# A change to a kernel

A Trainium2 kernel in Tile for eight cores. Each change is traced through the code before it is run; then its result is given, and at the end why.

## The inputs

From the reference program:

~~~python
kernel_name = 'mk_perceiver_d1_seqx_r4_761e1c'
~~~

The reference program's inputs, by name, type and shape, before any split over the cores:

~~~text
x: bfloat16 [2, 256, 256]
ctx_1024: bfloat16 [2, 4096, 256]
L0_xattn_w_q: bfloat16 [256, 256]
L0_xattn_w_kv: bfloat16 [256, 32]
L0_xattn_w_concat: bfloat16 [256, 256]
L0_attn_W_qkv: bfloat16 [256, 3072]
L0_attn_b_qkv: bfloat16 [3072]
L0_attn_W_out: bfloat16 [1024, 256]
L0_attn_b_out: bfloat16 [256]
L0_ffn_gate_w: bfloat16 [16, 256]
L0_ffn_gate_bias: bfloat16 [16]
L0_ffn_Wg: bfloat16 [16, 128, 256]
L0_ffn_Wu: bfloat16 [16, 128, 256]
L0_ffn_Wd: bfloat16 [16, 256, 128]
L0_ffn_Ws_g: bfloat16 [256, 256]
L0_ffn_Ws_u: bfloat16 [256, 256]
L0_ffn_Ws_d: bfloat16 [256, 256]
~~~

## The kernel

This version passes the check below. Lines that stand in the diff are not repeated here, as marked.

~~~python
import concourse.bass as bass
import concourse.tile as tile
from concourse import mybir
from concourse.masks import make_identity
BF = mybir.dt.bfloat16
F32 = mybir.dt.float32
ACT = mybir.ActivationFunctionType
ALU = mybir.AluOpType
AX = mybir.AxisListType
ET = mybir.EngineType
ALL = [list(range(8))]
R8 = ("core_a", "core_b", "hbm")
R4 = ("core_b", "hbm")
def input_shard_spec():
    return {
        "x": ("core_a", R4, None),
        "ctx_1024": ("core_a", R4, None),
        "L0_ffn_Wg": (R8, None, None),
        "L0_ffn_Wu": (R8, None, None),
        "L0_ffn_Wd": (R8, None, None),
        "L0_ffn_Ws_g": (R8, None),
        "L0_ffn_Ws_u": (R8, None),
        "L0_ffn_Ws_d": (R8, None),
    }
VW = 17
WG, WU, WD, WSG, WSU, WSD, WTOT = 0, 512, 1024, 1536, 1600, 1664, 1728
def kernel(tc, ins, outs):
    nc = tc.nc
    V, S, G, T, SP = nc.vector, nc.scalar, nc.gpsimd, nc.tensor, nc.sync
    mm = T.matmul
    with (
        tc.sbuf_pool(name="c", bufs=1) as cp,
        tc.sbuf_pool(name="w", bufs=3) as wp,
        tc.psum_pool(name="ps", bufs=1) as pp,
        tc.manual_schedule(engines={ET.PE, ET.Activation, ET.DVE, ET.Pool, ET.SP}),
    ):
        def tl(shape, dt, name):
            return cp.tile(shape, dt, name=name)
        def bk(bank, name, dt=F32, n=1):
            return pp.tile([128, (512 if dt == F32 else 1024) * n], dt, offset=2048 * bank, name=name)
        x_in = tl([64, 256], BF, "x_in")
        ctx = tl([128, 8, 256], BF, "ctx")
        wq = tl([128, 2, 256], BF, "wq")
        wkv = tl([128, 2, 32], BF, "wkv")
        csrc = ins["ctx_1024"][0].rearrange("(p c) d -> p c d", c=8)
        SP.dma_start(out=x_in[:], in_=ins["x"][0])
        S.dma_start(out=ctx[:, 0:2, :], in_=csrc[:, 0:2, :])
        SP.dma_start(out=wkv[:], in_=ins["L0_xattn_w_kv"].rearrange("(c p) n -> p c n", p=128))
        S.dma_start(out=ctx[:, 2:4, :], in_=csrc[:, 2:4, :])
        SP.dma_start(out=wq[:], in_=ins["L0_xattn_w_q"].rearrange("(c p) n -> p c n", p=128))
        SP.dma_start(out=ctx[:, 4:8, :], in_=csrc[:, 4:8, :])
        wnat = tl([128, 3, 2, 256], BF, "wnat")
        wdn = tl([128, 2, 2, 128], BF, "wdn")
        wsn = tl([32, 3, 256], BF, "wsn")
        SP.dma_start(out=wnat[:, 0], in_=ins["L0_ffn_Wg"].rearrange("e i h -> i e h"))
        SP.dma_start(out=wnat[:, 1], in_=ins["L0_ffn_Wu"].rearrange("e i h -> i e h"))
        for e in range(2):
            SP.dma_start(out=wdn[:, e], in_=ins["L0_ffn_Wd"][e].rearrange("(c p) i -> p c i", p=128))
        for n, nm in enumerate(("g", "u", "d")):
            SP.dma_start(out=wsn[:, n], in_=ins["L0_ffn_Ws_" + nm][:, :])
        wqkv = tl([128, 2, 3072], BF, "wqkv")
        wqs = ins["L0_attn_W_qkv"].rearrange("(c p) n -> p c n", p=128)
        SP.dma_start(out=wqkv[:, :, 1024:2048], in_=wqs[:, :, 1024:2048])
        wc = tl([128, 2, 256], BF, "wc")
        for hf in range(2):
            SP.dma_start(out=wc[64 * hf:64 * hf + 64], in_=ins["L0_xattn_w_concat"][128 * hf:128 * hf + 128].rearrange("(t p) n -> p t n", t=2))
        wout = tl([128, 8, 256], BF, "wout")
        SP.dma_start(out=wout[:], in_=ins["L0_attn_W_out"].rearrange("(k p) n -> p k n", p=128))
        bq = tl([128, 8], BF, "bq")
        bv = tl([128, 8], BF, "bv")
        bo = tl([1, 256], BF, "bo")
        gw = tl([16, 256], BF, "gw")
        gb = tl([1, 16], BF, "gb")
        bqkv = ins["L0_attn_b_qkv"]
        with nc.allow_non_contiguous_dma(reason="small bias"):
            SP.dma_start(out=bq[:], in_=bqkv[0:1024].rearrange("(k p) -> p k", p=128))
            SP.dma_start(out=bv[:], in_=bqkv[2048:3072].rearrange("(k p) -> p k", p=128))
# ... lines 78 to 85 stand in the diff
        ident = tl([128, 128], BF, "ident")
        make_identity(nc, ident[:])
        G.memset(mhalf[:], -0.5)
        mask = tl([128, 4, 2], BF, "mask")
# ... lines 90 to 96 stand in the diff
        ones1 = tl([1, 64], BF, "ones1")
        G.memset(ones1[:], 1.0)
        vs = tl([128, 2, 16, 65], BF, "vs")
        G.memset(vs[:, :, :, 64:65], 1.0)
        idx = tl([64, 16], F32, "idx")
        G.iota(idx[:], pattern=[[1, 16]], base=0, channel_multiplier=0, allow_small_or_imprecise_dtypes=True)
        g8 = tl([64, 8], F32, "g8")
        G.memset(g8[:], -1e30)
        def pe_warm(dst, n):
            for _ in range(n):
                mm(dst, lhsT=zer[:, 0:128], rhs=zer[:, 0:dst.shape[-1]], start=True, stop=True, skip_group_check=True)
        wz = bk(4, "wz")
        pe_warm(wz[:, 0:512], 6)
        st = tl([64, 6], F32, "st")
        mv = tl([64, 2], F32, "mv")
        V.bn_stats(out=st[:], in_=x_in[:])
        V.bn_aggr(out=mv[:], in_=st[:])
        ve = tl([64, 1], F32, "ve")
        V.tensor_scalar(out=ve[:], in0=mv[:, 1:2], scalar1=1e-5, scalar2=None, op0=ALU.add)
        rs = tl([64, 1], F32, "rs")
        G.tensor_tensor(out=rs[:], in0=ve[:], in1=mhalf[0:64, 0:1], op=ALU.pow)
        xn = tl([64, 256], BF, "xn")
        V.tensor_scalar(out=xn[:], in0=x_in[:], scalar1=mv[:, 0:1], scalar2=rs[:], op0=ALU.subtract, op1=ALU.mult)
# ... lines 120 to 126 stand in the diff
                for c in range(2):
                    T.transpose(ps[:, (c * 2 + k) * 128:(c * 2 + k + 1) * 128], ctx[:, 2 * p + k, c * 128:(c + 1) * 128], ident[:])
            eng(ctxT[:, :, p * 256:(p + 1) * 256], ps[:, 0:512].rearrange("p (c k) -> p c k", c=2))
        def ctx_K(p, eng, bank):
            ps = bk(bank, f"kps{p}")
            for c in range(2):
                mm(ps[:, 0:256], lhsT=wk8[:, c].rearrange("p a b -> p (a b)"), rhs=ctxT[:, c, p * 256:(p + 1) * 256], start=(c == 0), stop=(c == 1))
            eng(K8[:, p * 256:(p + 1) * 256], ps[:, 0:256])
        vps_ = [None]
        def ctx_V(p):
            for ch in (2 * p, 2 * p + 1):
                for c in range(2):
                    mm(vps_[0][:, ch * 16:(ch + 1) * 16], lhsT=ctxT[:, c, ch * 128:(ch + 1) * 128], rhs=wkv[:, c, 16:32], start=(ch == 0 and c == 0), stop=(c == 1), skip_group_check=True)
        ctx_T(0, S.copy, 0)
        tps = bk(5, "tps1", BF)
        for c in range(2):
            T.transpose(tps[:, c * 64:(c + 1) * 64], xn[:, c * 128:(c + 1) * 128], ident[0:64, 0:64])
        xnT = tl([128, 2, 64], BF, "xnT")
        V.tensor_copy(xnT[:].rearrange("p c f -> p (c f)"), tps[:, 0:128])
        ctx_T(1, S.copy, 1)
        qps = bk(6, "qps")
        for hf in range(2):
            for c in range(2):
                mm(qps[:, hf * 64:(hf + 1) * 64], lhsT=wq[:, c, hf * 128:(hf + 1) * 128], rhs=xnT[:, c, :], start=(c == 0), stop=(c == 1))
        ctx_K(0, S.copy, 7)
        Qbd = tl([128, 2, 8, 64], BF, "Qbd")
        for hf in range(2):
            V.tensor_tensor(
                out=Qbd[:, hf],
# ... lines 156 to 172 stand in the diff
            if i >= NIT:
                return
            sps[i] = bk(2 * (i % 2), f"sps{i}", F32, 2)
            for u, (c, hf) in enumerate(units[i]):
                mm(sps[i][:, u * 512:(u + 1) * 512], lhsT=kt(c), rhs=Qbd[:, hf].rearrange("p a b -> p (a b)"), start=True, stop=True)
        def do_exp(i):
            Pt[i] = wp.tile([128, 1024], BF, name=f"P{i}", tag="P", bufs=4)
            S.activation(Pt[i][:], sps[i][:], ACT.Exp, scale=0.25)
        def do_PV(i):
            for u, (c, hf) in enumerate(units[i]):
                for rb in range(4):
                    j = hf * 4 + rb
                    mm(
                        ops_[0][:, j * VW:(j + 1) * VW], lhsT=Pt[i][:, (u * 4 + rb) * 128:(u * 4 + rb + 1) * 128], rhs=vt(c),
# ... lines 187 to 202 stand in the diff
        ops_[0] = bk(4, "ops")
        tb = [0]
        def pt(name, dt=BF):
            tb[0] ^= 1
            return bk(5 + tb[0], name, dt)
        bg = {}
        def at(i):
            def deco(f):
# ... lines 211 to 218 stand in the diff
                cc.wait_inc(cc.sems[0], n, acquire=[dst])
# ... lines 220 to 252 stand in the diff
            ps = pt(f"wps{m}")
            for e in range(2):
                for c in range(2):
# ... lines 256 to 266 stand in the diff
                for c in range(2):
                    k = n * 2 + c
                    T.transpose(ps[:, k * 32:(k + 1) * 32], wsn[:, n, c * 128:(c + 1) * 128], ident[0:32, 0:32])
            V.tensor_copy(wt[:, WSG:WSG + 192], ps[:, 0:192])
            gather(wall[:], wt[:], "w")
            for m, off in ((0, WSG), (1, WSU)):
# ... lines 273 to 287 stand in the diff
        wcc = tl([128, 2, 256], BF, "wcc")
        woutc = tl([128, 8, 256], BF, "woutc")
        boc = tl([1, 256], BF, "boc")
        wmean = tl([128, 10], F32, "wmean")
        bmean = tl([1, 1], F32, "bmean")
        @at(12)
        def _():
            V.tensor_scalar(out=xc[:], in0=x_in[:], scalar1=mv[:, 0:1], scalar2=None, op0=ALU.subtract)
            V.tensor_copy(xch[:], xc[:])
            V.tensor_tensor(out=xcl[:], in0=xc[:], in1=xch[:], op=ALU.subtract)
        @at(18)
        def _():
            V.reduce_sum(out=wmean[:, 0:2], in_=wc[:], axis=AX.X)
            V.tensor_scalar(out=wmean[:, 0:2], in0=wmean[:, 0:2], scalar1=1.0 / 256, scalar2=None, op0=ALU.mult)
            for t in range(2):
                V.tensor_scalar(out=wcc[:, t], in0=wc[:, t], scalar1=wmean[:, t:t + 1], scalar2=None, op0=ALU.subtract)
        def wo_mean(k4):
            V.reduce_sum(out=wmean[:, 2 + k4 * 4:6 + k4 * 4], in_=wout[:, 4 * k4:4 * k4 + 4], axis=AX.X)
            V.tensor_scalar(out=wmean[:, 2 + k4 * 4:6 + k4 * 4], in0=wmean[:, 2 + k4 * 4:6 + k4 * 4], scalar1=1.0 / 256, scalar2=None, op0=ALU.mult)
            for k in range(4 * k4, 4 * k4 + 4):
                V.tensor_scalar(out=woutc[:, k], in0=wout[:, k], scalar1=wmean[:, 2 + k:3 + k], scalar2=None, op0=ALU.subtract)
        at(19)(lambda: wo_mean(0))
        at(21)(lambda: wo_mean(1))
# ... lines 311 to 326 stand in the diff
            V.tensor_scalar(out=gwc[:], in0=gw[:], scalar1=gm1[:], scalar2=None, op0=ALU.subtract)
        @at(24)
        def _():
            acc[0] = bk(7, "acc")
            a = acc[0]
            for c in range(2):
                mm(a[:, c * 64:(c + 1) * 64], lhsT=xch[:, c * 128:(c + 1) * 128], rhs=ident[0:64, 0:64], start=(c == 0), stop=False, skip_group_check=True)
            for c in range(2):
                mm(a[:, c * 64:(c + 1) * 64], lhsT=xcl[:, c * 128:(c + 1) * 128], rhs=ident[0:64, 0:64], start=False, stop=False, skip_group_check=True)
            mm(a[0:64, 128:384], lhsT=ident[0:64, 0:64], rhs=x_in[:], start=False, stop=False, skip_group_check=True)
        def const_c(ks):
            for k in ks:
                for c in range(2):
                    mm(acc[0][:, c * 64:(c + 1) * 64], lhsT=woutc[:, k, c * 128:(c + 1) * 128], rhs=bv[:, k:k + 1].to_broadcast([128, 64]), start=False, stop=False, skip_group_check=True)
        def const_r(ks):
            for k in ks:
# ... lines 343 to 365 stand in the diff
            if i == 1:
                do_PV(0)
            if i >= 1:
                do_PV(i)
# ... lines 370 to 387 stand in the diff
        on = tl([128, 8, 16], BF, "on")
# ... lines 389 to 395 stand in the diff
            for t in range(2):
                mm(x1ps[:, c * 64:(c + 1) * 64], lhsT=wcc[:, t, c * 128:(c + 1) * 128], rhs=oT[:, t * 64:(t + 1) * 64], start=False, stop=(t == 1), skip_group_check=True)
        x1T = tl([128, 2, 64], BF, "x1T")
# ... lines 399 to 436 stand in the diff
                for j in range(4 * hf, 4 * hf + 4):
                    for hp in range(2):
                        mm(
                            gps[c][hp][:, j * 64:(j + 1) * 64],
                            lhsT=wkT[64 * hp:64 * hp + 64, j, c * 128:(c + 1) * 128],
                            rhs=QS[64 * hp:64 * hp + 64, j, :], start=True, stop=True, skip_group_check=True,
                        )
# ... lines 444 to 455 stand in the diff
                mm(vkp[:, kc_:kc_ + 1], lhsT=sqk[:, c, 2 * kc_:2 * kc_ + 2, :].rearrange("p r f -> p (r f)"), rhs=onesm[:, 0:1], start=(c == 0), stop=(c == 1), skip_group_check=True)
        vk = tl([128, 2], F32, "vk")
# ... lines 458 to 483 stand in the diff
                col = (jj % 4) * 65
                for par in range(2):
                    h = par * 8 + jj
                    pc = (h % 2) * 512 + (h // 2) * 64
                    for kc_ in range(2):
# ... lines 489 to 499 stand in the diff
                V.tensor_copy(o2T[:, 2 * aa:2 * aa + 2, :].rearrange("p a b -> p (a b)"), ps[:, 0:256])
            else:
                S.copy(o2T[:, 2 * aa:2 * aa + 2, :].rearrange("p a b -> p (a b)"), ps[:, 0:256])
        for aa in range(2):
            for J in range(2 * aa, 2 * aa + 2):
                for par in range(2):
                    for c in range(2):
# ... lines 507 to 533 stand in the diff
        V.scalar_tensor_tensor(out=sfc[:], in0=th[:], scalar=0.5, in1=gb5[:], op0=ALU.mult, op1=ALU.add)
        s4 = sfc[:].rearrange("p (g e) -> p g e", e=4)
        pr = tl([64, 4, 6], F32, "pr")
        V.tensor_tensor(out=pr[:, :, 0:2], in0=s4[:, :, 0:2], in1=s4[:, :, 2:4], op=ALU.add)
        V.tensor_tensor(out=pr[:, :, 2:5], in0=s4[:, :, 0:3], in1=s4[:, :, 1:4], op=ALU.add)
        V.tensor_tensor(out=pr[:, :, 5:6], in0=s4[:, :, 0:1], in1=s4[:, :, 3:4], op=ALU.add)
        sc = tl([64, 16], F32, "sc")
        V.tensor_scalar(out=sc[:], in0=th[:], scalar1=0.5, scalar2=0.5, op0=ALU.mult, op1=ALU.add)
        V.tensor_reduce(out=g8[:, 0:4], in_=pr[:], op=ALU.max, axis=AX.X)
        gm = tl([64, 8], F32, "gm")
        V.max(out=gm[:], in_=g8[:])
        pen = tl([64, 4], F32, "pen")
        V.tensor_scalar(out=pen[:], in0=g8[:, 0:4], scalar1=gm[:, 1:2], scalar2=-1e30, op0=ALU.is_lt, op1=ALU.mult)
        msk = tl([64, 16], F32, "msk")
        V.tensor_tensor(out=msk[:].rearrange("p (g e) -> p g e", e=4), in0=s4, in1=pen[:].rearrange("p (g o) -> p g o", o=1).to_broadcast([64, 4, 4]), op=ALU.add)
        em = tl([64, 8], F32, "em")
        V.max(out=em[:], in_=msk[:])
        cw = tl([64, 16], F32, "cw")
        sm = tl([64, 1], F32, "sm")
        V.scalar_tensor_tensor(out=cw[:], in0=msk[:], scalar=em[:, 3:4], in1=sc[:], op0=ALU.is_ge, op1=ALU.mult, accum_out=sm[:])
        V.tensor_scalar(out=sm[:], in0=sm[:], scalar1=1e-20, scalar2=None, op0=ALU.add)
        V.reciprocal(sm[:], sm[:])
        cwb = tl([64, 16], BF, "cwb")
        V.tensor_scalar(out=cwb[:], in0=cw[:], scalar1=sm[:], scalar2=2.5, op0=ALU.mult, op1=ALU.mult)
        sg = tl([128, 1152], BF, "sg")
# ... lines 559 to 565 stand in the diff
                    dst = (gq, uq)[m][e // 8][:, (e % 8) * 64:(e % 8 + 1) * 64]
                else:
                    dst = shp[:, m * 128 + (e - 16) * 64:m * 128 + (e - 15) * 64]
                for c in range(2):
                    o = off + (e % 2) * 256 + c * 128
                    lt = wall[:, e // 2, o:o + 128] if e < 16 else wsT[:, m, c, (e - 16) * 128:(e - 15) * 128]
                    mm(dst, lhsT=lt, rhs=x2T[:, c, :], start=(c == 0), stop=(c == 1))
        ORD = (0, 2, 1, 3)
        for q4 in ORD:
            for e in range(4 * q4, 4 * q4 + 4):
                proj(e)
            cs = slice(q4 * 256, (q4 + 1) * 256)
            ls = slice((q4 % 2) * 256, (q4 % 2 + 1) * 256)
            S.activation(sg[:, cs], gq[q4 // 2][:, ls], ACT.Silu)
            S.copy(uu[:, cs], uq[q4 // 2][:, ls])
        proj(16)
        proj(17)
# ... lines 583 to 594 stand in the diff
        r2p = tl([64, 1], F32, "r2p")
        G.tensor_scalar(out=r2p[:], in0=r2[:], scalar1=1.0, scalar2=None, op0=ALU.add)
        mr = tl([64, 1], F32, "mr")
# ... lines 598 to 604 stand in the diff
            if e < 16:
                rt = wall[:, e // 2, WD + (e % 2) * 256:WD + (e % 2) * 256 + 256]
            else:
                rt = wall[:, :, WSD + (e - 16) * 32:WSD + (e - 16) * 32 + 32]
            mm(yp[0:64, 0:256], lhsT=hh[:, e * 64:(e + 1) * 64], rhs=rt, start=(k == 0), stop=(k == 17))
            k += 1
        down(16)
        down(17)
        for q4 in ORD:
            cs = slice(q4 * 256, (q4 + 1) * 256)
            V.tensor_tensor(out=gu[:, cs], in0=sg[:, cs], in1=uu[:, cs], op=ALU.mult)
        for q4 in ORD:
            cs = slice(q4 * 256, (q4 + 1) * 256)
            V.tensor_tensor(out=hh[:, cs], in0=gu[:, cs], in1=cwp[q4 // 2][:, (q4 % 2) * 256:(q4 % 2 + 1) * 256], op=ALU.mult)
            for e in range(4 * q4, 4 * q4 + 4):
                down(e)
        x3 = tl([64, 256], BF, "x3")
        V.tensor_tensor(out=x3[:], in0=yp[0:64, 0:256], in1=x2s[:], op=ALU.add)
        fin = tl([64, 8, 256], BF, "fin")
        gather(fin[:], x3[:], "fin")
        SP.dma_start(out=outs[0].rearrange("b (r p) f -> p (b r) f", p=64), in_=fin[:])
~~~

## The check

Each version is built for the chip and then run in the instruction-level simulator with its race detector on. The run must end, and the outputs must be finite and agree with the reference within bounds. A version can fail by a data race, a semaphore race, a deadlock, NaN or inf, wrong values, a read of memory that it has not written, or a refusal by the build. The simulator fills memory that was never written with NaN and refuses most reads of bytes that still belong to an earlier tile. Tile gives a tile its slot at its first write; tiles of one tag take their slots in the order in which the code first writes them, while other ready work may be reordered; a deadlock over slots is found when the kernel is built. The race detector takes semaphore waits and drains, with what follows from them, as order. Queue order serves between TensorE's matmuls and transposes, except in the row-tile case below; on another engine it does not order a compute instruction's write after an earlier compute instruction's read, whatever the distance. It also counts as data races, when nothing orders them, two engines on one PSUM bank and 32-partition quadrant, reads included; two matmuls from different row tiles of one tiling mode into one bank and quadrant; and two Pool instructions in which different Q7 cores both read or both write the same 16 partitions, the cores being counted from each operand's start partition. A wait on an engine's compute instruction covers its earlier compute instructions. Most reads of SBUF or PSUM bytes last written under another tensor's name are refused, padding included.

## Change 1, to the kernel above

~~~diff
--- before.py
+++ after.py
@@ -78,8 +78,6 @@
         SP.dma_start(out=bo[:], in_=ins["L0_attn_b_out"].rearrange("(o n) -> o n", o=1))
         SP.dma_start(out=gw[:], in_=ins["L0_ffn_gate_w"][:, :])
         SP.dma_start(out=gb[:], in_=ins["L0_ffn_gate_bias"].rearrange("(o n) -> o n", o=1))
-        SP.dma_start(out=wqkv[:, :, 0:1024], in_=wqs[:, :, 0:1024])
-        SP.dma_start(out=wqkv[:, :, 2048:3072], in_=wqs[:, :, 2048:3072])
         zer = tl([128, 512], BF, "zer")
         V.memset(zer[:], 0.0)
         mhalf = tl([128, 64], F32, "mhalf")
@@ -90,7 +88,9 @@
         G.memset(mask[:], 1.0)
         G.affine_select(out=mask[:], in_=mask[:], compare_op=ALU.is_ge, fill=0.0, base=0, pattern=[[-16, 4], [-64, 2]], channel_multiplier=1)
         G.affine_select(out=mask[:], in_=mask[:], compare_op=ALU.is_ge, fill=0.0, base=15, pattern=[[16, 4], [64, 2]], channel_multiplier=-1)
-        pv = tl([128, 8, VW], BF, "pv")
+        pay = tl([128, 1024 + 8 * VW], BF, "pay")
+        K8 = pay[:, 0:1024]
+        pv = pay[:, 1024:].rearrange("p (c v) -> p c v", v=VW)
         G.memset(pv[:, :, 16:17], 1.0)
         onesm = tl([128, 128], BF, "onesm")
         G.memset(onesm[:], 1.0 / 256)
@@ -120,7 +120,6 @@
         wk8 = tl([128, 2, 8, 16], BF, "wk8")
         V.tensor_copy(wk8[:], wkv[:, :, 0:16].rearrange("p c (o d) -> p c o d", o=1).to_broadcast([128, 2, 8, 16]))
         ctxT = tl([128, 2, 1024], BF, "ctxT")
-        K8 = tl([128, 1024], BF, "K8")
         def ctx_T(p, eng, bank):
             ps = bk(bank, f"cps{p}", BF)
             for k in range(2):
@@ -156,17 +155,17 @@
                 in0=qps[:, hf * 64:(hf + 1) * 64].rearrange("p (o q) -> p o q", o=1).to_broadcast([128, 8, 64]),
                 in1=mask[:].rearrange("p a (b o) -> p (a b) o", o=1).to_broadcast([128, 8, 64]), op=ALU.mult,
             )
-        K8o = tl([128, 3, 1024], BF, "K8o")
-        pvo = tl([128, 3, 8 * VW], BF, "pvo")
+        ko = [tl([128, 512], BF, f"koa{j}") for j in range(3)], [tl([128, 512 + 8 * VW], BF, f"kob{j}") for j in range(3)]
+        order = [(0, c) for c in range(8)] + [(j, c) for j in (1, 2, 3) for c in range(4)] + [(j, c) for j in (1, 2, 3) for c in range(4, 8)]
         ops_ = [None]
         first = [True]
         NIT = 32
         def kt(i):
-            s, ch = divmod(i, 8)
-            return (K8[:] if s == 0 else K8o[:, s - 1])[:, ch * 128:(ch + 1) * 128]
+            s_, ch = order[i]
+            return K8[:, ch * 128:(ch + 1) * 128] if s_ == 0 else ko[ch // 4][s_ - 1][:, (ch % 4) * 128:(ch % 4 + 1) * 128]
         def vt(i):
-            s, ch = divmod(i, 8)
-            return pv[:, ch, :] if s == 0 else pvo[:, s - 1, ch * VW:(ch + 1) * VW]
+            s_, ch = order[i]
+            return pv[:, ch, :] if s_ == 0 else ko[1][s_ - 1][:, 512 + ch * VW:512 + (ch + 1) * VW]
         sps, Pt = {}, {}
         units = [[(0, 0), (1, 0)], [(0, 1), (1, 1)]] + [[(c, 0), (c, 1)] for c in range(2, NIT)]
         def do_S(i):
@@ -187,16 +186,16 @@
                         start=first[0], stop=(i == NIT - 1), skip_group_check=True,
                     )
                     first[0] = False
+        ctx_K(1, S.copy, 5)
         do_S(0)
         ctx_T(2, V.tensor_copy, 2)
         ctx_T(3, V.tensor_copy, 3)
-        ctx_K(1, S.copy, 5)
-        do_S(1)
         vps_[0] = bk(4, "vps_")
         ctx_V(0)
         ctx_V(1)
         ctx_K(2, V.tensor_copy, 6)
         ctx_K(3, V.tensor_copy, 7)
+        do_S(1)
         ctx_V(2)
         ctx_V(3)
         V.tensor_copy(pv[:, :, 0:16], vps_[0][:, 0:128].rearrange("p (k v) -> p k v", v=16))
@@ -211,8 +210,8 @@
                 bg.setdefault(i, []).append(f)
                 return f
             return deco
-        every_k = tl([16, 8, 1024], BF, "every_k")
-        every_v = tl([128, 8, 8 * VW], BF, "every_v")
+        every_a = tl([128, 8, 512], BF, "every_a")
+        every_b = tl([128, 8, 512 + 8 * VW], BF, "every_b")
         def gather(dst, src, nm):
             with tc.collective(replica_groups=ALL, shared_outs=[dst], sems=1) as cc:
                 n = cc.remote_dma_broadcast_einops(dst, src, remote_sem=cc.sems[0], repeat="R p f -> S p R f")
@@ -220,33 +219,22 @@
         slots = {}
         @at(0)
         def _():
-            gather(every_k[:], K8[0:16, :], "k")
-            gather(every_v[:], pv[:].rearrange("p a b -> p (a b)"), "v")
+            gather(every_a[:], pay[:, 0:512], "ka")
+            gather(every_b[:], pay[:, 512:], "kb")
+            G.dma_start(out=wqkv[:, :, 0:1024], in_=wqs[:, :, 0:1024])
+            G.dma_start(out=wqkv[:, :, 2048:3072], in_=wqs[:, :, 2048:3072])
         @at(1)
         def _():
             pid = V.partition_id()
             for j in range(3):
                 slots[j] = V.snap((pid // 4) * 4 + (pid + (j + 1)) % 4)
             slots["b"] = V.snap((pid // 4) * 4)
-        rep = tl([16, 8, 16], BF, "rep")
-        kc = tl([16, 3, 1024], BF, "kc")
-        @at(2)
-        def _():
-            V.tensor_copy(rep[:], ident[0:16, 0:16].rearrange("p (o d) -> p o d", o=1).to_broadcast([16, 8, 16]))
-        def rep_slot(j, half):
-            if half == 0:
-                V.tensor_copy(kc[:, j:j + 1, :], every_k[:, bass.ds(slots[j], 1), :])
-            ps = pt(f"rep{j}{half}", F32)
-            mm(ps[:], lhsT=rep[:].rearrange("p a b -> p (a b)"), rhs=kc[:, j, half * 512:(half + 1) * 512], start=True, stop=True)
-            V.tensor_copy(K8o[:, j, half * 512:(half + 1) * 512], ps[:])
-            if half == 0:
-                V.tensor_copy(pvo[:, j:j + 1, :], every_v[:, bass.ds(slots[j], 1), :])
-        at(4)(lambda: rep_slot(0, 0))
-        at(5)(lambda: rep_slot(0, 1))
-        at(8)(lambda: rep_slot(1, 0))
-        at(9)(lambda: rep_slot(1, 1))
-        at(16)(lambda: rep_slot(2, 0))
-        at(17)(lambda: rep_slot(2, 1))
+        def take(j, b):
+            ev = every_b if b else every_a
+            V.tensor_copy(ko[b][j][:].rearrange("p (o f) -> p o f", o=1), ev[:, bass.ds(slots[j], 1), :])
+        for j in range(3):
+            at(4)(lambda j=j: take(j, 0))
+            at(10)(lambda j=j: take(j, 1))
         wt = tl([128, WTOT], BF, "wt")
         wall = tl([128, 8, WTOT], BF, "wall")
         def wtr(m, off):
@@ -256,11 +244,11 @@
                     k = e * 2 + c
                     T.transpose(ps[:, k * 128:(k + 1) * 128], wnat[:, m, e, c * 128:(c + 1) * 128] if m < 2 else wdn[:, e, c, :], ident[:])
             V.tensor_copy(wt[:, off:off + 512], ps[:, 0:512])
-        at(6)(lambda: wtr(0, WG))
-        at(7)(lambda: wtr(1, WU))
-        at(10)(lambda: wtr(2, WD))
+        at(3)(lambda: wtr(0, WG))
+        at(5)(lambda: wtr(1, WU))
+        at(7)(lambda: wtr(2, WD))
         wsT = tl([128, 2, 2, 256], BF, "wsT")
-        @at(11)
+        @at(9)
         def _():
             ps = pt("wps3")
             for n in range(3):
@@ -273,15 +261,13 @@
                 for c in range(2):
                     G.tensor_copy(wsT[:, m, c, :].rearrange("p (r f) -> p r f", r=8), wall[:, :, off + c * 32:off + c * 32 + 32])
         wkT = tl([128, 8, 256], BF, "wkT")
-        def wk_tr(J):
-            ps = pt(f"wk{J}")
+        def wk_tr(J, bank):
+            ps = bk(bank, f"wk{J}", BF)
             for jj in range(2):
                 j = J * 2 + jj
                 for c in range(2):
                     T.transpose(ps[:, (jj * 2 + c) * 128:(jj * 2 + c + 1) * 128], wqkv[:, c, 1024 + j * 128:1024 + (j + 1) * 128], ident[:])
-            V.tensor_copy(wkT[:, 2 * J:2 * J + 2, :].rearrange("p a b -> p (a b)"), ps[:, 0:512])
-        for J in range(4):
-            at(20 + J)(lambda J=J: wk_tr(J))
+            S.activation(wkT[:, 2 * J:2 * J + 2, :].rearrange("p a b -> p (a b)"), ps[:, 0:512], ACT.Copy, scale=0.125)
         xc = tl([64, 256], F32, "xc")
         xch = tl([64, 256], BF, "xch")
         xcl = tl([64, 256], BF, "xcl")
@@ -311,16 +297,14 @@
         acc = [None]
         gwT = tl([128, 2, 16], F32, "gwT")
         gb5 = tl([64, 16], F32, "gb5")
-        bqf = tl([128, 8], F32, "bqf")
         ident32 = tl([64, 64], F32, "ident32")
         gwc = tl([16, 256], F32, "gwc")
         gm1 = tl([16, 1], F32, "gm1")
-        @at(23)
+        @at(20)
         def _():
             V.reduce_sum(out=bmean[:], in_=bo[:], axis=AX.X)
             V.tensor_scalar(out=bmean[:], in0=bmean[:], scalar1=1.0 / 256, scalar2=None, op0=ALU.mult)
             V.tensor_scalar(out=boc[:], in0=bo[:], scalar1=bmean[:], scalar2=None, op0=ALU.subtract)
-            V.tensor_copy(bqf[:], bq[:])
             V.tensor_copy(ident32[:], ident[0:64, 0:64])
             V.reduce_sum(out=gm1[:], in_=gw[:], axis=AX.X)
             V.tensor_scalar(out=gm1[:], in0=gm1[:], scalar1=1.0 / 256, scalar2=None, op0=ALU.mult)
@@ -343,23 +327,28 @@
                 mm(acc[0][:, 128:384], lhsT=bv[:, k:k + 1].to_broadcast([128, 128]), rhs=wout[:, k, :], start=False, stop=False, skip_group_check=True)
         at(25)(lambda: const_c((0, 1, 2, 3)))
         at(26)(lambda: const_c((4, 5, 6, 7)))
-        at(27)(lambda: const_r((0, 1)))
-        at(28)(lambda: const_r((2, 3)))
-        at(29)(lambda: const_r((4, 5)))
-        at(30)(lambda: const_r((6, 7)))
-        @at(29)
-        def _():
-            a = acc[0]
-            for c in range(2):
-                mm(a[:, c * 64:(c + 1) * 64], lhsT=boc[:, c * 128:(c + 1) * 128], rhs=ones1[:], start=False, stop=False, skip_group_check=True)
-            mm(a[0:64, 128:384], lhsT=ones1[:], rhs=bo[:], start=False, stop=False, skip_group_check=True)
+        @at(22)
+        def _():
             ps = pt("gwp", F32)
             for c in range(2):
                 T.transpose(ps[:, c * 16:(c + 1) * 16], gwc[:, c * 128:(c + 1) * 128], ident32[0:16, 0:16])
             mm(ps[0:64, 32:48], lhsT=ones1[:], rhs=gb[:], start=True, stop=True, skip_group_check=True)
-            V.tensor_copy(gwT[:].rearrange("p a b -> p (a b)"), ps[:, 0:32])
+            V.tensor_scalar(out=gwT[:].rearrange("p a b -> p (a b)"), in0=ps[:, 0:32], scalar1=0.5, scalar2=None, op0=ALU.mult)
             V.scalar_tensor_tensor(out=gb5[:], in0=idx[:], scalar=-2.0 ** -22, in1=ps[0:64, 32:48], op0=ALU.mult, op1=ALU.add)
             V.tensor_scalar(out=gb5[:], in0=gb5[:], scalar1=0.5, scalar2=None, op0=ALU.add)
+        x1ps_ = [None]
+        @at(28)
+        def _():
+            x1ps_[0] = bk(5, "x1ps")
+            for c in range(2):
+                mm(x1ps_[0][:, c * 64:(c + 1) * 64], lhsT=xch[:, c * 128:(c + 1) * 128], rhs=ident[0:64, 0:64], start=(c == 0), stop=False, skip_group_check=True)
+            a = acc[0]
+            for c in range(2):
+                mm(a[:, c * 64:(c + 1) * 64], lhsT=boc[:, c * 128:(c + 1) * 128], rhs=ones1[:], start=False, stop=False, skip_group_check=True)
+        epsr = tl([1, 64], F32, "epsr")
+        one_f = tl([1, 64], F32, "one_f")
+        G.memset(epsr[:], 256e-5)
+        G.memset(one_f[:], 1.0)
         for i in range(NIT):
             do_exp(i)
             do_S(i + 2)
@@ -370,18 +359,9 @@
             for f in bg.get(i, ()):
                 f()
         a = acc[0]
-        def warm(dst, n, w=256):
-            for _ in range(n):
-                mm(dst[:, 0:w], lhsT=zer[:, 0:128], rhs=zer[:, 0:w], start=True, stop=True, skip_group_check=True)
-        x1ps = bk(5, "x1ps")
-        for c in range(2):
-            mm(x1ps[:, c * 64:(c + 1) * 64], lhsT=xch[:, c * 128:(c + 1) * 128], rhs=ident[0:64, 0:64], start=(c == 0), stop=False, skip_group_check=True)
-        g00 = bk(0, "g00")
-        g01 = bk(1, "g01")
-        g10 = bk(2, "g10")
-        g11 = bk(3, "g11")
-        gps = [[g00, g01], [g10, g11]]
-        warm(g00, 6)
+        x1ps = x1ps_[0]
+        for J in range(2):
+            wk_tr(J, J)
         o3 = ops_[0][:, 0:8 * VW].rearrange("p (j v) -> p j v", v=VW)
         rden = tl([128, 8, 1], F32, "rden")
         V.reciprocal(rden[:], o3[:, :, 16:17])
@@ -389,7 +369,7 @@
         V.tensor_tensor(out=on[:], in0=o3[:, :, 0:16], in1=rden[:].to_broadcast([128, 8, 16]), op=ALU.mult)
         ps = bk(6, "otp", BF)
         T.transpose(ps[:, 0:128], on[:].rearrange("p a b -> p (a b)"), ident[:])
-        warm(g00, 3)
+        wk_tr(2, 2)
         oT = tl([128, 128], BF, "oT")
         V.tensor_copy(oT[:], ps[:, 0:128])
         for c in range(2):
@@ -399,38 +379,44 @@
         V.tensor_copy(x1T[:].rearrange("p a b -> p (a b)"), x1ps[:, 0:128])
         ev2 = tl([128, 8, 128], BF, "ev2")
         gather(ev2[:], x1T[:].rearrange("p a b -> p (a b)"), "x1")
+        wk_tr(3, 3)
+        vps = bk(6, "vps")
+        mm(vps[0:64, 0:64], lhsT=one_f[:], rhs=epsr[:], start=True, stop=False)
         for c in range(2):
-            for t in range(2):
-                mm(a[:, c * 64:(c + 1) * 64], lhsT=wcc[:, t, c * 128:(c + 1) * 128], rhs=oT[:, t * 64:(t + 1) * 64], start=False, stop=False, skip_group_check=True)
-        for t in range(2):
-            mm(a[0:64, 128:384], lhsT=oT[:, t * 64:(t + 1) * 64], rhs=wc[:, t, :], start=False, stop=False, skip_group_check=True)
-        vps = bk(6, "vps")
-        for c in range(2):
-            mm(vps[0:64, 0:64], lhsT=x1T[:, c, :], rhs=x1T[:, c, :], start=(c == 0), stop=(c == 1))
+            mm(vps[0:64, 0:64], lhsT=x1T[:, c, :], rhs=x1T[:, c, :], start=False, stop=(c == 1))
         veb = tl([64, 1], F32, "veb")
         gsc = tl([64, 64], F32, "gsc")
         V.scalar_tensor_tensor(out=gsc[:], in0=vps[0:64, 0:64], scalar=1.0 / 256, in1=ident32[:], op0=ALU.mult, op1=ALU.mult, accum_out=veb[:])
-        V.tensor_scalar(out=veb[:], in0=veb[:], scalar1=1e-5, scalar2=None, op0=ALU.add)
         rq = tl([64, 1], F32, "rq")
         G.tensor_tensor(out=rq[:], in0=veb[:], in1=mhalf[0:64, 0:1], op=ALU.pow)
         q2 = bk(4, "q2")
         for j in range(8):
             for c in range(2):
                 mm(q2[:, j * 64:(j + 1) * 64], lhsT=wqkv[:, c, j * 128:(j + 1) * 128], rhs=x1T[:, c, :], start=(c == 0), stop=(c == 1))
-        warm(g00, 4)
+        q2s = tl([128, 512], F32, "q2s")
+        S.copy(q2s[:], q2[:])
+        for c in range(2):
+            for t in range(2):
+                mm(a[:, c * 64:(c + 1) * 64], lhsT=wcc[:, t, c * 128:(c + 1) * 128], rhs=oT[:, t * 64:(t + 1) * 64], start=False, stop=False, skip_group_check=True)
+        const_r((0, 1))
         rBp = bk(5, "rBp")
         mm(rBp[:, 0:64], lhsT=rq[:].to_broadcast([64, 128]), rhs=ident32[:], start=True, stop=True)
-        rB = tl([128, 64], F32, "rB")
-        S.copy(rB[:], rBp[:, 0:64])
-        warm(g00, 6)
+        const_r((2, 3, 4, 5, 6, 7))
         QS = tl([128, 8, 64], BF, "QS")
         QR = tl([128, 8, 64], BF, "QR")
         for hf in range(2):
             sl = slice(4 * hf, 4 * hf + 4)
-            V.tensor_tensor(out=QR[:, sl], in0=q2[:, hf * 256:(hf + 1) * 256].rearrange("p (j q) -> p j q", j=4), in1=rB[:].rearrange("p (o q) -> p o q", o=1).to_broadcast([128, 4, 64]), op=ALU.mult)
+            V.tensor_tensor(out=QR[:, sl], in0=q2s[:, hf * 256:(hf + 1) * 256].rearrange("p (j q) -> p j q", j=4), in1=rBp[:, 0:64].rearrange("p (o q) -> p o q", o=1).to_broadcast([128, 4, 64]), op=ALU.mult)
         for hf in range(2):
             sl = slice(4 * hf, 4 * hf + 4)
-            V.tensor_tensor(out=QS[:, sl], in0=QR[:, sl], in1=bqf[:, sl].rearrange("p (j o) -> p j o", o=1).to_broadcast([128, 4, 64]), op=ALU.add)
+            V.tensor_tensor(out=QS[:, sl], in0=QR[:, sl], in1=bq[:, sl].rearrange("p (j o) -> p j o", o=1).to_broadcast([128, 4, 64]), op=ALU.add)
+        xT = tl([128, 2, 4, 64], BF, "xT")
+        V.tensor_copy(xT[:].rearrange("p c r f -> p r c f"), ev2[:, bass.ds(slots["b"], 4), :].rearrange("p r (c f) -> p r c f", c=2))
+        def xk(c, kc_):
+            return xT[:, c, 2 * kc_:2 * kc_ + 2, :].rearrange("p r f -> p (r f)")
+        sqk = tl([128, 2, 4, 64], BF, "sqk")
+        V.tensor_tensor(out=sqk[:], in0=xT[:], in1=xT[:], op=ALU.mult)
+        gps = [[bk(0, "g00"), bk(1, "g01")], [bk(2, "g10"), bk(3, "g11")]]
         Gs = tl([128, 2, 1024], BF, "Gs")
         for hf in range(2):
             for c in range(2):
@@ -444,12 +430,9 @@
         for c in range(2):
             S.copy(Gs[:, c, 0:512], gps[c][0][:])
             V.tensor_copy(Gs[:, c, 512:1024], gps[c][1][:])
-        xT = tl([128, 2, 4, 64], BF, "xT")
-        V.tensor_copy(xT[:].rearrange("p c r f -> p r c f"), ev2[:, bass.ds(slots["b"], 4), :].rearrange("p r (c f) -> p r c f", c=2))
-        def xk(c, kc_):
-            return xT[:, c, 2 * kc_:2 * kc_ + 2, :].rearrange("p r f -> p (r f)")
-        sqk = tl([128, 2, 4, 64], BF, "sqk")
-        V.tensor_tensor(out=sqk[:], in0=xT[:], in1=xT[:], op=ALU.mult)
+        for t in range(2):
+            mm(a[0:64, 128:384], lhsT=oT[:, t * 64:(t + 1) * 64], rhs=wc[:, t, :], start=False, stop=False, skip_group_check=True)
+        mm(a[0:64, 128:384], lhsT=ones1[:], rhs=bo[:], start=False, stop=False, skip_group_check=True)
         vkp = bk(6, "vkp")
         for kc_ in range(2):
             for c in range(2):
@@ -458,26 +441,28 @@
         V.tensor_scalar(out=vk[:], in0=vkp[:, 0:2], scalar1=1e-5, scalar2=None, op0=ALU.add)
         rk = tl([128, 2], F32, "rk")
         G.tensor_tensor(out=rk[:], in0=vk[:], in1=mhalf[:, 0:2], op=ALU.pow)
-        rk8 = tl([128, 2], F32, "rk8")
-        G.tensor_scalar(out=rk8[:], in0=rk[:], scalar1=0.125, scalar2=None, op0=ALU.mult)
+        def v_mm(kc_, half, bank):
+            vp = bk(bank, f"v{kc_}{half}")
+            for c in range(2):
+                mm(vp[:], lhsT=xk(c, kc_), rhs=wqkv[:, c, 2048 + half * 512:2048 + (half + 1) * 512], start=(c == 0), stop=(c == 1))
+            V.tensor_scalar(out=vs[:, kc_, half * 8:(half + 1) * 8, 0:64], in0=vp[:].rearrange("p (h d) -> p h d", d=64), scalar1=rk[:, kc_:kc_ + 1], scalar2=None, op0=ALU.mult)
         Ps = tl([128, 2, 1024], BF, "Ps")
-        s2 = [bk(4, "s20", F32, 2), bk(0, "s21", F32, 2)]
+        v_mm(0, 0, 4)
+        v_mm(0, 1, 5)
         for kc_ in range(2):
-            for half in range(2):
-                for c in range(2):
-                    mm(s2[kc_][:, half * 512:(half + 1) * 512], lhsT=xk(c, kc_), rhs=Gs[:, c, half * 512:(half + 1) * 512], start=(c == 0), stop=(c == 1))
-            S.activation(Ps[:, kc_, :], s2[kc_][:], ACT.Exp, scale=rk8[:, kc_:kc_ + 1])
+            s2 = bk(2 * kc_, f"s2{kc_}", F32, 2)
+            for c in range(2):
+                for half in range(2):
+                    mm(s2[:, half * 512:(half + 1) * 512], lhsT=xk(c, kc_), rhs=Gs[:, c, half * 512:(half + 1) * 512], start=(c == 0), stop=(c == 1))
+            S.activation(Ps[:, kc_, :], s2[:], ACT.Exp, scale=rk[:, kc_:kc_ + 1])
+        v_mm(1, 0, 6)
+        v_mm(1, 1, 4)
         dsl = tl([1, 1], F32, "dsl")
         S.activation(dsl[:], g8[0:1, 0:1], ACT.Silu)
-        for kc_, half, bank in ((0, 0, 2), (0, 1, 3), (1, 0, 6), (1, 1, 2)):
-            vp = bk(bank, f"v{kc_}{half}")
-            for c in range(2):
-                mm(vp[:], lhsT=xk(c, kc_), rhs=wqkv[:, c, 2048 + half * 512:2048 + (half + 1) * 512], start=(c == 0), stop=(c == 1))
-            V.tensor_scalar(out=vs[:, kc_, half * 8:(half + 1) * 8, 0:64], in0=vp[:].rearrange("p (h d) -> p h d", d=64), scalar1=rk[:, kc_:kc_ + 1], scalar2=None, op0=ALU.mult)
         o2 = tl([128, 8, 64], BF, "o2")
         rd2 = tl([128, 2, 4, 1], F32, "rd2")
         o2T = tl([128, 4, 128], BF, "o2T")
-        opt = [bk(4, "op0"), bk(5, "op1")]
+        opt = [bk(0, "op0"), bk(1, "op1")]
         for aa in range(2):
             opv = opt[aa][:, 0:260].rearrange("p (j v) -> p j v", v=65)
             for jj in range(4 * aa, 4 * aa + 4):
@@ -489,11 +474,8 @@
                         mm(opt[aa][64 * par:64 * par + 64, col:col + 65], lhsT=Ps[:, kc_, pc:pc + 64], rhs=vs[:, kc_, h, :], start=(kc_ == 0), stop=(kc_ == 1))
             V.reciprocal(rd2[:, aa], opv[:, :, 64:65])
             V.tensor_tensor(out=o2[:, 4 * aa:4 * aa + 4, :], in0=opv[:, :, 0:64], in1=rd2[:, aa].to_broadcast([128, 4, 64]), op=ALU.mult)
-        gq = [bk(0, "gq0"), bk(1, "gq1")]
-        uq = [bk(4, "uq0"), bk(5, "uq1")]
         for aa in range(2):
-            warm(gq[0], 2)
-            ps = bk(3 if aa == 0 else 6, f"o2t{aa}", BF)
+            ps = bk(2 + aa, f"o2t{aa}", BF)
             for J in range(2 * aa, 2 * aa + 2):
                 T.transpose(ps[:, (J % 2) * 128:(J % 2 + 1) * 128], o2[:, 2 * J:2 * J + 2, :].rearrange("p a b -> p (a b)"), ident[:])
             if aa == 0:
@@ -507,27 +489,24 @@
                         mm(a[:, c * 64:(c + 1) * 64], lhsT=woutc[:, par * 4 + J, c * 128:(c + 1) * 128], rhs=o2T[:, J, par * 64:(par + 1) * 64], start=False, stop=(J == 3 and par == 1), skip_group_check=True)
         x2f = tl([128, 2, 64], F32, "x2f")
         V.tensor_copy(x2f[:].rearrange("p a b -> p (a b)"), a[:, 0:128])
-        sq2 = tl([128, 2, 64], BF, "sq2")
-        S.activation(sq2[:], x2f[:], ACT.Square)
-        warm(gq[0], 2)
-        var = bk(2, "var")
-        lg = bk(3, "lg")
+        lg = bk(2, "lg")
+        var = bk(6, "var")
+        mm(var[0:64, 0:64], lhsT=one_f[:], rhs=epsr[:], start=True, stop=False)
+        for c in range(2):
+            mm(var[0:64, 0:64], lhsT=x2f[:, c, :], rhs=x2f[:, c, :], start=False, stop=(c == 1))
         for c in range(2):
             mm(lg[0:64, 0:16], lhsT=x2f[:, c, :], rhs=gwT[:, c, :], start=(c == 0), stop=(c == 1))
-        for c in range(2):
-            mm(var[0:64, 0:1], lhsT=sq2[:, c, :], rhs=onesm[:, 0:1], start=(c == 0), stop=(c == 1))
         ve2 = tl([64, 1], F32, "ve2")
-        V.tensor_scalar(out=ve2[:], in0=var[0:64, 0:1], scalar1=1e-5, scalar2=None, op0=ALU.add)
+        V.scalar_tensor_tensor(out=gsc[:], in0=var[0:64, 0:64], scalar=1.0 / 256, in1=ident32[:], op0=ALU.mult, op1=ALU.mult, accum_out=ve2[:])
         r2 = tl([64, 1], F32, "r2")
         G.tensor_tensor(out=r2[:], in0=ve2[:], in1=mhalf[0:64, 0:1], op=ALU.pow)
-        r2h = tl([64, 1], F32, "r2h")
-        G.tensor_scalar(out=r2h[:], in0=r2[:], scalar1=0.5, scalar2=None, op0=ALU.mult)
         th = tl([64, 16], F32, "th")
-        S.activation(th[:], lg[0:64, 0:16], ACT.Tanh, scale=r2h[:])
-        warm(gq[0], 6)
-        r2B = bk(6, "r2B")
+        S.activation(th[:], lg[0:64, 0:16], ACT.Tanh, scale=r2[:])
+        for J in range(4):
+            for par in range(2):
+                mm(a[0:64, 128:384], lhsT=o2T[:, J, par * 64:(par + 1) * 64], rhs=wout[:, par * 4 + J, :], start=False, stop=(J == 3 and par == 1), skip_group_check=True)
+        r2B = bk(3, "r2B")
         mm(r2B[:, 0:64], lhsT=r2[:].to_broadcast([64, 128]), rhs=ident32[:], start=True, stop=True)
-        warm(gq[0], 3)
         x2T = tl([128, 2, 64], BF, "x2T")
         V.tensor_tensor(out=x2T[:], in0=x2f[:], in1=r2B[:, 0:64].rearrange("p (o q) -> p o q", o=1).to_broadcast([128, 2, 64]), op=ALU.mult)
         sfc = tl([64, 16], F32, "sfc")
@@ -559,7 +538,9 @@
         uu = tl([128, 1152], BF, "uu")
         gu = tl([128, 1024], BF, "gu")
         hh = tl([128, 1152], BF, "hh")
-        shp = bk(2, "shp")
+        shp = bk(6, "shp")
+        gq = [bk(0, "gq0"), bk(1, "gq1")]
+        uq = [bk(4, "uq0"), bk(5, "uq1")]
         def proj(e):
             for m, off in ((0, WG), (1, WU)):
                 if e < 16:
@@ -583,12 +564,9 @@
         S.activation(sg[:, 1024:1152], shp[:, 0:128], ACT.Silu)
         S.copy(uu[:, 1024:1152], shp[:, 128:256])
         G.tensor_tensor(out=hh[:, 1024:1152], in0=sg[:, 1024:1152], in1=uu[:, 1024:1152], op=ALU.mult)
-        cwp = [bk(3, "cwp0"), bk(6, "cwp1")]
+        cwp = [bk(2, "cwp0"), bk(3, "cwp1")]
         for e in range(16):
             mm(cwp[e // 8][:, (e % 8) * 64:(e % 8 + 1) * 64], lhsT=cwb[:, e:e + 1].to_broadcast([64, 128]), rhs=ident[0:64, 0:64], start=True, stop=True)
-        for J in range(4):
-            for par in range(2):
-                mm(a[0:64, 128:384], lhsT=o2T[:, J, par * 64:(par + 1) * 64], rhs=wout[:, par * 4 + J, :], start=False, stop=(J == 3 and par == 1), skip_group_check=True)
         x2 = tl([64, 256], F32, "x2")
         xsum = tl([64, 1], F32, "xsum")
         S.activation(x2[:], a[0:64, 128:384], ACT.Copy, accum_out=xsum[:])
@@ -598,7 +576,7 @@
         G.tensor_scalar(out=mr[:], in0=xsum[:], scalar1=-1.0 / 256, scalar2=r2[:], op0=ALU.mult, op1=ALU.mult)
         x2s = tl([64, 256], F32, "x2s")
         G.tensor_scalar(out=x2s[:], in0=x2[:], scalar1=r2p[:], scalar2=mr[:], op0=ALU.mult, op1=ALU.add)
-        yp = bk(2, "yp")
+        yp = bk(6, "yp")
         k = 0
         def down(e):
             nonlocal k
~~~

### Trace

**Step 1. The hunks, in order.**
- The `wqkv` loads of columns 0:1024 and 2048:3072 leave the SP queue. They return as `G.dma_start` in the `at(0)` block.
- `pay` [128, 1160] BF is new, with `K8` = columns 0:1024 and `pv` = columns 1024:1160. The separate `K8` and `pv` tiles go.
- `K8o` and `pvo` become `ko`: three `koa{j}` [128, 512] and three `kob{j}` [128, 648]. The new list `order` is used in `kt` and `vt`.
- `ctx_K(1)` moves before `do_S(0)`, and `do_S(1)` moves after `ctx_K(3)`.
- `every_a` and `every_b` replace `every_k` and `every_v`. `take(j, b)` replaces `rep_slot`, at indices 4 and 10.
- `wtr` moves to 3, 5, 7 and the shared weights to 9. `wk_tr` moves to the tail, banks 0 to 3, on ScalarE with scale 0.125.
- `gwp` moves to 22 and `x1ps` (bank 5) to 28. `epsr` and `one_f` are new.
- In the tail the warm matmuls go, accumulations into `a` (bank 7) move, `q2s` is added, and banks for `v`, `s2`, `op`, `lg`, `var`, `shp`, `cwp`, `yp` change.

**Step 2. Moved loads.** Is `wqkv` columns 0:1024 read before its load? The first reader is the `q2` loop after the main loop, and columns 2048:3072 are first read in `v_mm`. The load stands in `at(0)`, so both readers come after it in the code and Tile draws the edge. `wk_tr` reads columns 1024:2048, whose SP load stays. No fault here.

**Step 3. `pay` and the early reorder.** `ctx_K(p)` writes `K8[:, p*256:(p+1)*256]` for p = 0..3, covering columns 0:1024. `G.memset(pv[:, :, 16:17], 1.0)` and `V.tensor_copy(pv[:, :, 0:16], ...)` cover all 17 columns of each of 8 chunks. So `pay` is written whole before the gathers in `at(0)`. `do_S(0)` uses units (0,0) and (1,0), that is `K8[:, 0:256]`, written by `ctx_K(0)`. `do_S(1)` uses banks 2 and 3, after the copies of `ctx_T(2)` and `ctx_T(3)` out of those banks. This hunk holds.

**Step 4. Indices of `order`.** Entries 0..7 are (0, 0..7). Entries 8..11 are (1, 0..3), 12..15 are (2, 0..3), 16..19 are (3, 0..3). Entries 20..23 are (1, 4..7), 24..27 are (2, 4..7), 28..31 are (3, 4..7). That makes 32, matching `NIT = 32`, and every pair appears once.

**Step 5. When K is read.** `kt(8)` has `s_` = 1, `ch` = 0, so it reads `ko[0][0][:, 0:128]`, which is `koa0`. The reader `do_S(8)` is issued at i = 6 through `do_S(i + 2)`. `take(0, 0)` stands at index 4, so `koa0` is written first. `kt(20)` = (1, 4) reads `ko[1][0][:, 0:128]`, issued at i = 18, after `take(0, 1)` at index 10. The K side is closed by `at(4)` and `at(10)`.

**Step 6. When V is read.** Is `ko[1]` needed earlier for V than for K? The line is `ko[1][s_ - 1][:, 512 + ch * VW:512 + (ch + 1) * VW]`. It always selects `ko[1]`, whatever `ch` is, since all of `pv` travels in the second gather. So the V of chunk (1, 0) lies in `kob0`, columns 512:529.

The loop body in code order is `do_exp(i)`, `do_S(i + 2)`, `if i == 1: do_PV(0)`, `if i >= 1: do_PV(i)`, then `for f in bg.get(i, ()): f()`. All its lines are printed, partly in the diff.

- i = 4: after `do_PV(4)`, the list runs `take(j, 0)` for j = 0, 1, 2. These write `koa0..2` only.
- i = 7: `do_PV(7)` has units (7, 0) and (7, 1). `vt(7)` is `pv[:, 7, :]`, written.
- i = 8: `do_PV(8)` has units (8, 0) and (8, 1). `order[8]` = (1, 0), so the matmul's `rhs=vt(8)` is `kob0[:, 512:529]`.
- i = 9: `vt(9)` is `kob0[:, 529:546]`.
- i = 10: `do_PV(10)` reads `kob0[:, 546:563]`, still before the list of index 10.
- After `do_PV(10)`: `take(0, 1)` makes the first write of `kob0`.

**Step 7. Does anything else write `kob0` before i = 8?** The only writer of `ko[b][j]` is the `V.tensor_copy` in `take`, with `b` = 1 only through `at(10)(lambda j=j: take(j, 1))`. No memset covers it. The removed `rep_slot(0, 0)` at index 4 had copied `pvo[:, 0]` in time for i = 8, and that copy is not replaced before index 10. A later write in the code cannot be a dependency of an earlier read: Tile tracks accesses in the order traced, so the copy at 10 would be held behind the matmuls of 8 to 10, not before them. The three iterations accumulate an unwritten operand into `ops` in bank 4 on every schedule.

**Step 8. The tail, briefly.**
- `QR` takes `q2s` from SBUF and `rBp` from PSUM. The Trainium skill's page "PSUM — Partial Sum Buffer" allows a VectorE instruction at most one tensor input from PSUM, and that is kept.
- Epsilon: `epsr` of 256e-5 times ones, scaled by 1/256, gives 1e-5. `scale=r2` with `gwT` halved equals the former `r2h`, and 0.125 moves from `rk8` into `wkT`.
- `x1ps` takes bank 5 at index 28, while `pt` was last called at 22. Its later `wcc` matmuls use `start=False`, so its one opening start stands.
- `s20` and `s21` use banks 0 to 3 after the copies into `Gs`. `op0` and `op1` reuse banks 0 and 1 after the first `Exp`, and Tile orders these.
- `wk_tr(J, J)` reuses banks 0 to 3 behind the last exponentials, an order Tile draws from the bank offsets.

None of these is a second fault.

**Step 9. Weighing.** The read at i = 8 is certain and comes long before the tail. The bytes were never written under the name `kob0`. Since the simulator fills memory with NaN, a NaN in `ops` would be the follow-on sign, but the read itself is the first event. A complaint at build about a tile with no slot is possible, and would still describe this unwritten read. The forecast is a failure by a read of memory that was never written.

Verdict before the run: it reads memory that it has not written, or goes out of bounds (chance of passing: 3 in 100).

### Result

The version read memory that it had not written, or went out of bounds.

~~~text
concourse.bass_interp.WorkerFailure: Worker process crashed during simulation: 2 (exit code 1), 3 (exit code 1), 4 (exit code 1), 5 (exit code 1), 6 (exit code 1), 8 (exit code 1)
Worker 2 raised RuntimeError: Attempt to read data for sbuf tensor kob0_219 (id: 43) accessed memory that's uninitialized
(The other workers' errors are in this exception's `raised`, and on stderr.)
~~~

## Trying a fix

Step 6 found this fault: `kob0_219` in worker 2's message is the tile `kob0`, whose columns 512:529 `do_PV(8)` reads as `vt(8)`, while its only writer, `take(0, 1)`, stands behind `do_PV(10)`. The `kob` copies have to precede index 8. Slots 2 and 3 are first read at 12 and 16.

~~~diff
--- before.py
+++ after.py
@@ -235,5 +235,5 @@
         for j in range(3):
             at(4)(lambda j=j: take(j, 0))
-            at(10)(lambda j=j: take(j, 1))
+            at(7)(lambda j=j: take(j, 1))
         wt = tl([128, WTOT], BF, "wt")
         wall = tl([128, 8, WTOT], BF, "wall")
~~~

The list of index 7 runs after `do_PV(7)` and before `do_PV(8)`, so all three `kob` tiles are written before their first V read; the K half is read only from `do_S(20)`. Slots are snapped at 1 and both gathers are sent at 0, so the earlier wait for the second gather closes no cycle. No tile or bank is added. The remaining risk is a fault in the reworked tail that the early crash hid. Chance of passing: 86 in 100.

The patched version passed the check.

The pass confirms that the copies at index 7 precede the first V reads and that the early crash hid no second fault that the check can see, on the simulator only, as the patched version was not run on a chip. The patch cures the fault. It moves the copies of all three slots three indices earlier; only `take(0, 1)` had to come before index 8, so slots 2 and 3 could have stayed at 10.

## Why change 1 failed

The rule that decides the case is that never-written memory may as a rule not be read, and it comes from the check. A copy that stands later in the code cannot supply an earlier read. Before the change, `rep_slot(0, 0)` at index 4 copied `pvo[:, 0]` before index 8. A chip would be harmed too (not run): the code gives those matmuls bytes that are not the peer's V, and they accumulate into `ops_`.

The trace in hindsight. The forecast of a failure was right. Step 6 decided it by setting the `vt` selection of `ko[1]` against index 10, and step 7 showed that there is no other writer. Recounted: 1024 + 8 * 17 = 1160, 512 + 136 = 648, 8 + 12 + 12 = 32 entries, first `ko` K read issued at i = 6, first `ko` V read at i = 8. Step 9 left open a complaint at build; the failure came in simulation, which settles that doubt. Step 8 cleared the tail by reading alone, and the first run stopped too early to test it. The patched version ran through the tail and passed the check.

To carry over. When a payload is split into pieces that arrive at different points of a software pipeline, check for each operand which piece holds it and compare the first iteration that reads it with the index at which that piece is copied in; here the V block of slot 1, kept whole in the second piece, is first read by `do_PV(8)`, so slot 1's copy of that piece had to stand before `do_PV(8)`.
